# A change to a kernel

A Trainium2 kernel in raw Bass. Each change is traced through the code before it is run; then its result is given, and at the end why.

## The inputs

From the reference program:

~~~python
kernel_name = 'mk_dlrm_tower_d1_rec_r8_2b71e3'
~~~

The reference program's inputs, by name, type and shape:

~~~text
r_dense_features: float32 [2048, 128]
ids: int32 [2048, 26]
tbl_0: float32 [1000, 128]
tbl_1: float32 [1000, 128]
tbl_2: float32 [125000, 128]
tbl_3: float32 [1250, 128]
tbl_4: float32 [1000, 128]
tbl_5: float32 [12500, 128]
tbl_6: float32 [12500, 128]
tbl_7: float32 [12500, 128]
tbl_8: float32 [1000, 128]
tbl_9: float32 [1000, 128]
tbl_10: float32 [1000, 128]
tbl_11: float32 [12500, 128]
tbl_12: float32 [1000, 128]
tbl_13: float32 [1250, 128]
tbl_14: float32 [12500, 128]
tbl_15: float32 [12500, 128]
tbl_16: float32 [1000, 128]
tbl_17: float32 [1250, 128]
tbl_18: float32 [12500, 128]
tbl_19: float32 [1000, 128]
tbl_20: float32 [12500, 128]
tbl_21: float32 [1000, 128]
tbl_22: float32 [12500, 128]
tbl_23: float32 [1250, 128]
tbl_24: float32 [1000, 128]
tbl_25: float32 [1000, 128]
W_top1: float32 [607, 512]
b_top1: float32 [512]
W_top2: float32 [512, 256]
b_top2: float32 [256]
W_top3: float32 [256, 1]
~~~

## The kernel

This version passes the check below.

~~~python
import concourse.bass as bass
from concourse import mybir
from concourse.alu_op_type import AluOpType as ALU
from contextlib import ExitStack
import itertools
B, F, D = 2048, 26, 128
ROWS = [1000, 1000, 125000, 1250, 1000, 12500, 12500, 12500, 1000, 1000, 1000, 12500, 1000,
        1250, 12500, 12500, 1000, 1250, 12500, 1000, 12500, 1000, 12500, 1250, 1000, 1000]
N1, N2 = 512, 256
P = 128
NF = F + 1
SMALL = min(ROWS)
LOOKUPS = (12, 12, 11, 11)
NO = min(LOOKUPS)
ONEHOT = [f for f in range(F) if ROWS[f] == SMALL][:max(LOOKUPS)]
GATHERED = [f for f in range(F) if f not in ONEHOT]
CH = 256
TILES = CH // P
NCH = B // CH
BOTH = 2 * CH
NPAIR = NCH // 2
Q = 4
NI = NF
QS = CH // Q
PACK = 2
TILE = P // (Q // PACK)
ALONE = len(GATHERED) // 2
UNITS = 2 * ALONE + 1
UNIT = [GATHERED[2 * u:2 * u + 2] for u in range(ALONE)]
ODD = ONEHOT[NO]
RING = 6
RPP = 8
TP = SMALL // RPP
PARTS = 4
PROWS = RPP // PARTS
PLACES = 3
IDSLOTS = 6
RAWS = 8
GPU = 8
GUNITS = QS // GPU
NJ = NF - 1
PAIRS = NF * (NF - 1) // 2
DIST = NF // 2
ZC = -(-PAIRS // P)
ZR = PAIRS // ZC
ZI = ZR // DIST
LAYER2 = 4
EXTRA = (LOOKUPS[0] + 2, LOOKUPS[0] + 3)
HALF = RPP * D // 2
WARM = 24
FIRST = ("i0 a0 b0 i1 s1 l0 c0 i2 s2 l1 c1 i3 s3 r0 l2 c2 i4 s4 r1 l3 c3 i5 s5 r2 l4 c4 s6 i6 r3 l5 c5 s7 i7 r4 "
         "l6 c6 s8 i8 r5 l7 c7 s9 i9 r6 f l8 c8 s10 i10 l9 c9 s11 i11 r8 l10 c10 j0 l11 c11 r9 e0 e1 e2 e3 r10 j1 "
         "e4 e5 g j2 e6 e7 r11 j3 j4 j5")
SECOND = ("l0 q12 l1 q13 l2 l3 q14 d0 d1 d2 d3 d4 d5 d6 c0 d7 c1 c2 c3 r0 o0 o1 o2 r1 o3 r2 o4 i6 "
          "l4 c4 r3 i7 l5 c5 r4 i8 l6 c6 r5 l7 c7 i9 l8 c8 r6 i10 f l9 c9 i11 l10 c10 r8 l11 c11 r9 "
          "j0 m0 g m1 e0 e1 r10 e2 e3 e4 e5 e6 e7 r11 m2 j1 r12 m3 j2 j3 m4 r13 j4 j5")
LEAD = "l1 r0 o0 o1 r1 d0 d1 d2 d3 d4 d5 d6 c0 d7 c1 r2 o2 r3 o3 o4 r4 "
THIRD = ("l0 q14 " + LEAD + "l2 c2 l3 c3 r5 i6 l4 c4 r6 i7 l5 c5 i8 r7 f l6 c6 i9 l7 c7 r8 i10 l8 c8 r9 l9 c9 l10 c10 "
         "r10 j0 m0 g m1 r11 e0 e1 e2 e3 r12 e4 e5 e6 e7 r13 m2 j1 m3 r14 j2 j3 m4 j4 j5")
LAST = ("l0 " + LEAD + "l2 c2 l3 c3 r5 i6 l4 c4 r6 i7 l5 c5 i8 r7 f l6 c6 i9 l7 c7 r8 i10 l8 c8 r9 l9 c9 r10 g l10 c10 "
        "r11 m0 m1 r12 e0 e1 e2 e3 e4 e5 e6 e7")
TAIL = "k2 q13 k3 k4 q14 d0 d1 d2 d3 d4 d5 d6 d7 o0 o1 o2 o3 o4 m0 m1 m2 m3 m4"
ORDER = [FIRST, SECOND, THIRD, LAST, TAIL]
WEIGHT_DMAS = ZC + 6
DMA = 16
def steps(order):
    return [(step[0], int(step[1:] or 0)) for step in order.split()]
def looked(j):
    return sum(LOOKUPS[:j])
def has_odd(j):
    return LOOKUPS[j] == NO
def unit_no(j, u):
    return UNITS * j - sum(not has_odd(i) for i in range(j)) + u - (not has_odd(j) and u > ALONE)
def pair(row):
    i, d = divmod(row, DIST)
    if i == NF - 1:
        return NJ - DIST + d, NF - 1
    i, j = divmod(i * (NJ + 1) + d + 1, NJ)
    return min(i, j), max(i, j)
assert sorted(pair(row) for row in range(PAIRS)) == [(a, b) for a in range(NF) for b in range(a + 1, NF)]
Z_DMAS = ZC + 2
def dlrm_tower(nc, dense_t, dense_f, idx, ids_t, tables, w1, b1, w2, b2, w3, y):
    fp32, fp32r, i32, i16 = mybir.dt.float32, mybir.dt.float32r, mybir.dt.int32, mybir.dt.int16
    ACT = mybir.ActivationFunctionType
    dots_dram = nc.dram_tensor("dots_scratch", (2, NI * (NJ + 1), CH), fp32, kind="Internal").ap()
    ctx = ExitStack()
    with ctx:
        def sb(name, shape, dt):
            return ctx.enter_context(nc.sbuf_tensor(name, shape, dt))
        def ps(name, shape, dt):
            return ctx.enter_context(nc.psum_tensor(name, shape, dt))
        def sem(name):
            return ctx.enter_context(nc.semaphore(name))
        feat = sb("feat", [P, 2, CH, NF], fp32)
        table_hi = sb("table_hi", [P, NO + 1, RPP * D], fp32r)
        table_lo = sb("table_lo", [P, NO + 1, RPP * D], fp32r)
        onehot = sb("onehot", [P, PLACES, PROWS, BOTH], fp32r)
        ids_bc = sb("ids_bc", [P, IDSLOTS, BOTH], i16)
        rows = sb("rows", [P, RING, 2, TILES, D], fp32)
        dense_sb = sb("dense_sb", [P, CH], fp32)
        idx_sb = sb("idx_sb", [P, 2, UNITS * 2 * TILES], i32)
        dots = sb("dots", [P, PACK * NJ * QS], fp32)
        zt = sb("zt", [P, ZC + 1, CH], fp32)
        w1_sb = sb("w1_sb", [P, ZC + 1, N1], fp32)
        w2_sb = sb("w2_sb", [P, N1 // P, N2], fp32)
        w3_sb = sb("w3_sb", [P, N2], fp32)
        b1_sb = sb("b1_sb", [P, N1 // P], fp32)
        b2_sb = sb("b2_sb", [P, N2], fp32)
        h1 = sb("h1", [P, N1 // P, CH], fp32)
        h2 = sb("h2", [P, TILES, N2], fp32)
        y_sb = sb("y_sb", [P, B // P], fp32)
        row_i = sb("row_i", [P, 1], i32)
        row_f = sb("row_f", [P, 1], fp32)
        ident = sb("ident", [P, P], fp32)
        diag = h1[:, 2, 0:P].bitcast(i32)
        w1_dense2 = h1[:, 0:2, :].rearrange("p a b -> p (a b)")
        def raw_table(u):
            slot = u % RAWS
            if slot < 3:
                return dots[:, slot * RPP * D:(slot + 1) * RPP * D]
            if slot == 3:
                return zt[:].rearrange("p c b -> p (c b)")
            if slot == 4:
                return h1[:].rearrange("p c b -> p (c b)")
            if slot == 7:
                return w2_sb[:].rearrange("p c n -> p (c n)")
            return w1_sb[:, 2 * (slot - 5):2 * (slot - 4), :].rearrange("p c n -> p (c n)")
        tr_ps = ps("tr_ps", [P, 2, 2, CH], fp32)
        oh_ps = ps("oh_ps", [P, 2, BOTH], fp32)
        dot_ps = ps("dot_ps", [P, 2, 512], fp32)
        mlp_ps = ps("mlp_ps", [P, 2, 512], fp32)
        idx_loaded = [sem(f"idx_loaded{p}") for p in range(2)]
        ids_loaded = [sem(f"ids_loaded{s}") for s in range(IDSLOTS)]
        rows_loaded = [sem(f"rows_loaded{s}") for s in range(RING)]
        dense_loaded = sem("dense_loaded")
        table_loaded = [sem(f"table_loaded{u}") for u in range(NO + 1)]
        dense_out = sem("dense_out")
        weights_loaded = sem("weights_loaded")
        iotas_made = sem("iotas_made")
        ids_shifted = sem("ids_shifted")
        row_f_made = sem("row_f_made")
        ident_made = sem("ident_made")
        warmed = sem("warmed")
        half_loaded = sem("half_loaded")
        half_hi_made = sem("half_hi_made")
        half_lo_made = sem("half_lo_made")
        hi_made = sem("hi_made")
        lo_made = sem("lo_made")
        w1_summed = sem("w1_summed")
        onehot_made = sem("onehot_made")
        onehot_read = sem("onehot_read")
        transposed = sem("transposed")
        transposed_out = sem("transposed_out")
        looked_up_out = sem("looked_up_out")
        dots_done = sem("dots_done")
        dots_out_act = sem("dots_out_act")
        dots_out_dve = sem("dots_out_dve")
        dots_stored = sem("dots_stored")
        last_stored = sem("last_stored")
        z_loaded = [sem(f"z_loaded{p}") for p in range(2)]
        l1_done = sem("l1_done")
        h1_made = sem("h1_made")
        l2_done = sem("l2_done")
        h2_made = sem("h2_made")
        y_made = sem("y_made")
        y_stored = sem("y_stored")
        def onehot_part(m, part):
            return onehot[0:TP, (PARTS * m + part) % PLACES]
        def lookup_out(m):
            if m in EXTRA:
                return mlp_ps[:, EXTRA.index(m), :]
            return oh_ps[:, m % 2, :]
        def feat_view(par, fs):
            v = feat[:, par].rearrange("p b f -> p f b")
            return v[:, fs[0] + 1:fs[-1] + 2:max(fs[-1] - fs[0], 1)]
        def unit_view(u):
            if u == ALONE:
                return feat[:, :, :, ODD + 1]
            return feat_view(int(u > ALONE), UNIT[u % (ALONE + 1)])
        def spare(a, b):
            return feat[:, 0].rearrange("p b f -> p (b f)")[:, a:b]
        def z_of(n):
            if n >= NCH - 2:
                z = n - (NCH - 2)
                return spare(z * (ZC + 1) * CH, (z + 1) * (ZC + 1) * CH).rearrange("p (c b) -> p c b", b=CH)
            return zt[:]
        def dots_of(n):
            if n == NCH - 1:
                return spare(2 * (ZC + 1) * CH, 2 * (ZC + 1) * CH + PACK * NJ * QS)
            return dots[:]
        def dot_rows(t):
            return slice(TILE * t, TILE * t + PACK * NI)
        def dot_copy(n, v, t):
            dst = dots_of(n)[dot_rows(t)].rearrange("p (x g) -> p x g", g=QS)[:, :, v * GPU:(v + 1) * GPU]
            src = dot_ps[dot_rows(t), v % 2, 0:GPU * PACK * NJ].rearrange("p (g x) -> p x g", g=GPU)
            return dst, src
        def store_quarter(engine, n, q):
            products = dots_dram[n % 2, 0:NI * NJ, :].rearrange("(i j) b -> i j b", j=NJ)
            row = TILE * (q // PACK) + NI * (q % PACK)
            own = dots_of(n)[row:row + NI].rearrange("p (k j g) -> p k j g", k=PACK, j=NJ)
            engine.dma_start(products[:, :, q * QS:(q + 1) * QS], own[:, q % PACK]
                             ).then_inc(last_stored if n == NCH - 1 else dots_stored, DMA)
        block = ctx.enter_context(nc.Block())
        @block.sync
        def _(sp):
            def load_idx(j):
                if j >= 2:
                    sp.wait_ge(transposed, unit_no(j - 1, 0))
                sp.dma_start(idx_sb[:, j % 2, :], idx[j]).then_inc(idx_loaded[j % 2], DMA)
            def load_ids(m):
                if m >= IDSLOTS:
                    sp.wait_ge(onehot_made, PARTS * (m - IDSLOTS + 1))
                sp.dma_start(ids_bc[:, m % IDSLOTS, :], ids_t[m]).then_inc(ids_loaded[m % IDSLOTS], DMA)
            def load_dense(n):
                if n:
                    sp.wait_ge(dense_out, n)
                sp.dma_start(dense_sb[:], dense_f[n]).then_inc(dense_loaded, DMA)
            def load_first_table():
                raw = raw_table(0)
                src = tables[ONEHOT[0]].rearrange("(r c) d -> r (c d)", c=RPP)
                for half in range(2):
                    cs = slice(half * HALF, (half + 1) * HALF)
                    loaded = table_loaded[0] if half else half_loaded
                    sp.dma_start(raw[0:120, cs], src[0:120, cs]).then_inc(loaded, DMA)
                    sp.dma_start(raw[120:TP, cs], src[120:TP, cs]).then_inc(loaded, DMA)
            def load_table(u):
                raw = raw_table(u)
                src = tables[ONEHOT[u]].rearrange("(r c) d -> r (c d)", c=RPP)
                if u >= RAWS:
                    sp.wait_ge(lo_made, u - RAWS + 1)
                if u == 4:
                    sp.wait_ge(ident_made, 1)
                sp.dma_start(raw[0:120], src[0:120]).then_inc(table_loaded[u], DMA)
                sp.dma_start(raw[120:TP], src[120:TP]).then_inc(table_loaded[u], DMA)
            def store_products(n):
                sp.wait_ge(dots_out_act, GUNITS * (n + 1))
                sp.wait_ge(dots_out_dve, GUNITS * (n + 1))
                for q in range(Q if n < NCH - 1 else Q // 2):
                    store_quarter(sp, n, q)
            def make_z(n):
                z = z_of(n)
                loaded = z_loaded[n % 2]
                if 0 < n < NCH - 2:
                    sp.wait_ge(l1_done, N1 // P * n)
                sp.dma_start(z[:, ZC, :], dense_t[n]).then_inc(loaded, DMA)
                if n == NCH - 1:
                    sp.wait_ge(last_stored, Q * DMA)
                else:
                    sp.wait_ge(dots_stored, Q * DMA * (n + 1))
                for c in range(ZC):
                    i0, m = c * ZI, min(ZI, NF - 1 - c * ZI)
                    runs = dots_dram[n % 2, i0 * (NJ + 1) + 1:(i0 + m) * (NJ + 1) + 1, :]
                    sp.dma_start(z[0:m * DIST, c, :],
                                 runs.rearrange("(i d) b -> i d b", d=NJ + 1)[:, 0:DIST, :]
                                 ).then_inc(loaded, DMA)
                sp.dma_start(z[ZR - DIST:ZR, ZC - 1, :], dots_dram[n % 2, NI * NJ - DIST:NI * NJ, :]
                             ).then_inc(loaded, DMA)
            load_idx(0)
            load_first_table()
            for u in range(1, IDSLOTS):
                load_ids(u)
                load_table(u)
            for u in range(IDSLOTS, RAWS):
                load_table(u)
            load_dense(0)
            load_idx(1)
            for u in range(RAWS, NO + 1):
                load_table(u)
                load_ids(u - RAWS + IDSLOTS)
            for u in range(NO + 1 - RAWS + IDSLOTS, NO + 1):
                load_ids(u)
            load_dense(1)
            for u in range(3):
                load_ids(looked(1) + u)
            sp.wait_ge(lo_made, RAWS)
            for c in range(ZC):
                sp.dma_start(w1_sb[0:ZR, c, :], w1[D + c * ZR:D + (c + 1) * ZR, :]).then_inc(weights_loaded, DMA)
            sp.dma_start(w1_sb[:, ZC, :], w1[0:D, :]).then_inc(weights_loaded, DMA)
            sp.dma_start(w1_dense2, w1[D + PAIRS:, :]).then_inc(weights_loaded, DMA)
            sp.dma_start(w2_sb[:], w2.rearrange("(c p) n -> p c n", p=P)).then_inc(weights_loaded, DMA)
            sp.dma_start(w3_sb[:], w3.broadcast_to([P, N2])).then_inc(weights_loaded, DMA)
            sp.dma_start(b1_sb[:], b1).then_inc(weights_loaded, DMA)
            sp.dma_start(b2_sb[:], b2.broadcast_to([P, N2])).then_inc(weights_loaded, DMA)
            for j in range(NPAIR):
                n = 2 * j
                if j:
                    store_products(n - 1)
                    for u in range(IDSLOTS, NO - 2):
                        load_ids(looked(j) + u)
                    make_z(n - 1)
                    for u in range(NO - 2, LOOKUPS[j]):
                        load_ids(looked(j) + u)
                    load_dense(n + 1)
                if j < NPAIR - 1:
                    for u in range(0 if j else 3, IDSLOTS):
                        load_ids(looked(j + 1) + u)
                store_products(n)
                make_z(n)
                if j < NPAIR - 1:
                    load_dense(n + 2)
                if j < NPAIR - 2:
                    load_idx(j + 2)
            store_products(NCH - 1)
            make_z(NCH - 1)
            sp.wait_ge(y_made, TILES * NCH)
            sp.dma_start(y, y_sb[:]).then_inc(y_stored, DMA)
            sp.wait_ge(y_stored, DMA)
        @block.gpsimd
        def _(pool):
            nc.gpsimd.iota(row_i[:], [[1, 1]], base=0, channel_multiplier=-RPP)
            nc.gpsimd.iota(diag, [[1, P]], base=0, channel_multiplier=-1).then_inc(iotas_made, 1)
            for j, u in itertools.product(range(NPAIR), range(UNITS)):
                if u == ALONE and not has_odd(j):
                    continue
                i = unit_no(j, u)
                if u == 0:
                    pool.wait_ge(idx_loaded[j % 2], DMA * (j // 2 + 1))
                if i >= RING:
                    pool.wait_ge(transposed, i - RING + 1)
                for k in range(2):
                    f = ODD if u == ALONE else UNIT[u % (ALONE + 1)][k]
                    for t in range(TILES):
                        x = (2 * u + k) * TILES + t
                        nc.gpsimd.indirect_dma_start(
                            rows[:, i % RING, k, t, :], None, tables[f],
                            bass.IndirectOffsetOnAxis(ap=idx_sb[:, j % 2, x:x + 1], axis=0),
                        ).then_inc(rows_loaded[i % RING], DMA)
        @block.scalar
        def _(act):
            def split_first_hi(half):
                cs = slice(half * HALF, (half + 1) * HALF)
                act.wait_ge(table_loaded[0] if half else half_loaded, 2 * DMA)
                nc.scalar.activation(table_hi[0:TP, 0, cs], raw_table(0)[0:TP, cs], ACT.Copy
                                     ).then_inc(hi_made if half else half_hi_made, 1)
            def split_hi(u):
                act.wait_ge(table_loaded[u], 2 * DMA)
                nc.scalar.activation(table_hi[0:TP, u, :], raw_table(u)[0:TP], ACT.Copy).then_inc(hi_made, 1)
            def shift_ids(m):
                act.wait_ge(ids_loaded[m % IDSLOTS], DMA * (m // IDSLOTS + 1))
                ids = ids_bc[:, m % IDSLOTS, :]
                nc.scalar.activation(ids, ids, ACT.Identity, bias=row_f[:, 0:1]).then_inc(ids_shifted, 1)
            def dense_to_feat(n):
                act.wait_ge(dense_loaded, DMA * (n + 1))
                nc.scalar.activation(feat_view(n % 2, [-1])[:, 0], dense_sb[:], ACT.Copy).then_inc(dense_out, 1)
            def transposed_to_feat(j, u):
                i = unit_no(j, u)
                act.wait_ge(transposed, i + 1)
                nc.scalar.activation(unit_view(u), tr_ps[:, i % 2], ACT.Copy).then_inc(transposed_out, 1)
            def looked_up_to_feat(j, u):
                m = looked(j) + u
                act.wait_ge(onehot_read, PARTS * (m + 1))
                if j:
                    act.wait_ge(dots_done, 2 * j * GUNITS)
                both = feat[:, :, :, ONEHOT[u] + 1]
                nc.scalar.activation(both, lookup_out(m).rearrange("p (c b) -> p c b", c=2), ACT.Copy
                                     ).then_inc(looked_up_out, 1)
            def dots_to_sbuf(n, v):
                act.wait_ge(dots_done, n * GUNITS + v + 1)
                if v == 0 and 0 < n < NCH - 1:
                    act.wait_ge(dots_stored, Q * DMA * n)
                nc.scalar.activation(*dot_copy(n, v, 0), ACT.Copy).then_inc(dots_out_act, 1)
            def relu1(n, x):
                if n == 0 and x == 0:
                    act.wait_ge(weights_loaded, WEIGHT_DMAS * DMA)
                    act.wait_ge(w1_summed, 1)
                act.wait_ge(l1_done, n * (N1 // P) + x + 1)
                nc.scalar.activation(h1[:, x, :], mlp_ps[:, x % 2, 0:CH], ACT.Relu,
                                     bias=b1_sb[:, x:x + 1]).then_inc(h1_made, 1)
            act.dma_start(ids_bc[:, 0, :], ids_t[0]).then_inc(ids_loaded[0], DMA)
            act.wait_ge(iotas_made, 1)
            nc.scalar.activation(row_f[:], row_i[:], ACT.Copy).then_inc(row_f_made, 1)
            act.wait_ge(row_f_made, 1)
            for j in range(NPAIR + 1):
                n = 2 * j
                for kind, x in steps(ORDER[j]):
                    if kind == "i":
                        shift_ids(looked(j) + x)
                    if kind == "j":
                        shift_ids(looked(j + 1) + x)
                    if kind in "ab":
                        split_first_hi("ab".index(kind))
                    if kind == "s":
                        split_hi(x)
                    if kind == "c":
                        looked_up_to_feat(j, x)
                    if kind == "r":
                        transposed_to_feat(j, x)
                    if kind == "q":
                        transposed_to_feat(j - 1, x)
                    if kind == "f":
                        dense_to_feat(n)
                    if kind == "g":
                        dense_to_feat(n + 1)
                    if kind == "d":
                        dots_to_sbuf(n - 1, x)
                    if kind == "e":
                        dots_to_sbuf(n, x)
                    if kind in "kom" and x < LAYER2:
                        relu1(n - 3 + "kom".index(kind), x)
                    if kind == "d" and n == NCH and x == GUNITS - 1:
                        act.wait_ge(dots_out_act, GUNITS * NCH)
                        act.wait_ge(dots_out_dve, GUNITS * NCH)
                        for q in range(Q // 2, Q):
                            store_quarter(act, NCH - 1, q)
        @block.vector
        def _(dve):
            dve.wait_ge(iotas_made, 1)
            nc.vector.tensor_scalar(ident[:], diag, 0.0, None, ALU.is_equal).then_inc(ident_made, 1)
            def split_first_lo(half):
                cs = slice(half * HALF, (half + 1) * HALF)
                dve.wait_ge(hi_made if half else half_hi_made, 1)
                nc.vector.tensor_tensor(table_lo[0:TP, 0, cs], raw_table(0)[0:TP, cs],
                                        table_hi[0:TP, 0, cs].bitcast(fp32), ALU.subtract
                                        ).then_inc(lo_made if half else half_lo_made, 1)
            def split_lo(u):
                dve.wait_ge(hi_made, u + 1)
                nc.vector.tensor_tensor(table_lo[0:TP, u, :], raw_table(u)[0:TP],
                                        table_hi[0:TP, u, :].bitcast(fp32), ALU.subtract).then_inc(lo_made, 1)
            def make_part(m, part):
                if part == 0:
                    dve.wait_ge(ids_shifted, m + 1)
                if PARTS * m + part >= PLACES:
                    dve.wait_ge(onehot_read, PARTS * m + part + 1 - PLACES)
                for c in range(PROWS):
                    last = nc.vector.tensor_scalar(onehot_part(m, part)[:, c, :], ids_bc[0:TP, m % IDSLOTS, :],
                                                   float(part * PROWS + c), None, ALU.is_equal)
                last.then_inc(onehot_made, 1)
            def dots_to_sbuf(n):
                for v in range(GUNITS):
                    dve.wait_ge(dots_done, n * GUNITS + v + 1)
                    if v == 0 and 0 < n < NCH - 1:
                        dve.wait_ge(dots_stored, Q * DMA * n)
                    nc.vector.tensor_copy(*dot_copy(n, v, 1)).then_inc(dots_out_dve, 1)
            def layer3(n):
                if n:
                    dve.wait_ge(y_made, n * TILES)
                for t in range(TILES):
                    dve.wait_ge(l2_done, n * TILES + t + 1)
                    nc.vector.tensor_tensor(h2[:, t, :], mlp_ps[:, t, 0:N2], b2_sb[:], ALU.add).then_inc(h2_made, 1)
                for t in range(TILES):
                    dve.wait_ge(h2_made, n * TILES + t + 1)
                    nc.vector.scalar_tensor_tensor(h2[:, t, :], h2[:, t, :], 0.0, w3_sb[:], ALU.max, ALU.mult,
                                                   accum_out=y_sb[:, n * TILES + t:n * TILES + t + 1]
                                                   ).then_inc(y_made, 1)
            make_part(0, 0)
            split_first_lo(0)
            make_part(0, 1)
            split_first_lo(1)
            make_part(0, 2)
            make_part(0, 3)
            for u in range(1, NO + 1):
                split_lo(u)
                for part in range(PARTS):
                    make_part(u, part)
            for j in range(NPAIR):
                n = 2 * j
                lead = PARTS * (4 if j == 1 else 2)
                if j:
                    for i in range(PLACES, lead + PLACES):
                        make_part(looked(j) + i // PARTS, i % PARTS)
                    dots_to_sbuf(n - 1)
                    layer3(n - 2)
                    for i in range(lead + PLACES, LOOKUPS[j] * PARTS):
                        make_part(looked(j) + i // PARTS, i % PARTS)
                if j < NPAIR - 1:
                    for i in range(PLACES):
                        make_part(looked(j + 1) + i // PARTS, i % PARTS)
                dots_to_sbuf(n)
                if j == 0:
                    dve.wait_ge(weights_loaded, WEIGHT_DMAS * DMA)
                    nc.vector.tensor_tensor(w1_sb[:, ZC, :], w1_sb[:, ZC, :], w1_dense2, ALU.add
                                            ).then_inc(w1_summed, 1)
                elif j < NPAIR - 1:
                    layer3(n - 1)
            layer3(NCH - 3)
            dots_to_sbuf(NCH - 1)
            for n in range(NCH - 2, NCH):
                layer3(n)
        @block.tensor
        def _(pe):
            def transposes(j, u):
                i = unit_no(j, u)
                pe.wait_ge(rows_loaded[i % RING], DMA * TILES * 2 * (i // RING + 1))
                if i == 0:
                    pe.wait_ge(ident_made, 1)
                if i >= 2:
                    pe.wait_ge(transposed_out, i - 1)
                for k in range(2):
                    for t in range(TILES):
                        last = nc.tensor.transpose(tr_ps[:, i % 2, k, t * P:(t + 1) * P], rows[:, i % RING, k, t, :],
                                                   ident[:])
                last.then_inc(transposed, 1)
            def lookup(j, u):
                m = looked(j) + u
                if m == 0:
                    pe.wait_ge(half_hi_made, 1)
                    pe.wait_ge(half_lo_made, 1)
                elif j == 0:
                    pe.wait_ge(hi_made, u + 1)
                    pe.wait_ge(lo_made, u + 1)
                if m in EXTRA:
                    pe.wait_ge(warmed, 1)
                elif m >= 2:
                    pe.wait_ge(looked_up_out, m - 1 - 2 * (m - 2 in EXTRA))
                for part in range(PARTS):
                    if m == 0 and part == PARTS // 2:
                        pe.wait_ge(hi_made, 1)
                        pe.wait_ge(lo_made, 1)
                    pe.wait_ge(onehot_made, PARTS * m + part + 1)
                    for table in (table_hi, table_lo):
                        for c in range(PROWS):
                            row = part * PROWS + c
                            last = nc.tensor.matmul(lookup_out(m), table[0:TP, u, row * D:(row + 1) * D],
                                                    onehot_part(m, part)[:, c, :],
                                                    start=(table is table_hi and row == 0),
                                                    stop=(table is table_lo and row == RPP - 1))
                    last.then_inc(onehot_read, 1)
            def dot_products(n, v):
                if v == 0:
                    pe.wait_ge(transposed_out, unit_no(n // 2, UNITS if n % 2 else ALONE + has_odd(n // 2)))
                    pe.wait_ge(looked_up_out, looked(n // 2 + 1))
                    pe.wait_ge(dense_out, n + 1)
                if n or v >= 2:
                    pe.wait_ge(dots_out_act, n * GUNITS + v - 1)
                    pe.wait_ge(dots_out_dve, n * GUNITS + v - 1)
                for gi in range(GPU):
                    for t in range(Q // PACK):
                        b0 = Q * (v * GPU + gi) + PACK * t
                        batches = feat[:, n % 2, b0:b0 + PACK, :]
                        last = nc.tensor.matmul(dot_ps[dot_rows(t), v % 2, gi * PACK * NJ:(gi + 1) * PACK * NJ],
                                                batches.rearrange("p q f -> p (q f)"),
                                                batches[:, :, 0:NJ],
                                                start=True, stop=True)
                last.then_inc(dots_done, 1)
            def layer1(n, x):
                if x == 0:
                    pe.wait_ge(z_loaded[n % 2], DMA * Z_DMAS * (n // 2 + 1))
                    if n == 0:
                        pe.wait_ge(weights_loaded, WEIGHT_DMAS * DMA)
                        pe.wait_ge(w1_summed, 1)
                        pe.wait_ge(looked_up_out, EXTRA[-1] + 1)
                if x < 2 and n:
                    pe.wait_ge(h2_made, n * TILES - 1 + x)
                if x >= 2:
                    pe.wait_ge(h1_made, n * (N1 // P) + x - 1)
                for c in range(ZC + 1):
                    m = ZR if c < ZC else P
                    last = nc.tensor.matmul(mlp_ps[:, x % 2, 0:CH], w1_sb[0:m, c, x * P:(x + 1) * P],
                                            z_of(n)[0:m, c, :], start=(c == 0), stop=(c == ZC))
                last.then_inc(l1_done, 1)
            def layer2(n):
                for t in range(TILES):
                    for c in range(N1 // P):
                        if t == 0 and c in (0, N1 // P - 1):
                            pe.wait_ge(h1_made, (N1 // P) * (n + 1) - (c == 0))
                        last = nc.tensor.matmul(mlp_ps[:, t, 0:N2], h1[:, c, t * P:(t + 1) * P],
                                                w2_sb[:, c, :], start=(c == 0), stop=(c == N1 // P - 1))
                    last.then_inc(l2_done, 1)
            pe.wait_ge(ident_made, 1)
            for i in range(WARM):
                last = nc.tensor.transpose(mlp_ps[:, i % 2, 0:P], ident[:], ident[:])
            last.then_inc(warmed, 1)
            for j in range(NPAIR + 1):
                n = 2 * j
                for kind, x in steps(ORDER[j]):
                    if kind == "l":
                        lookup(j, x)
                    if kind == "r":
                        transposes(j, x)
                    if kind == "q":
                        transposes(j - 1, x)
                    if kind == "d":
                        dot_products(n - 1, x)
                    if kind == "e":
                        dot_products(n, x)
                    if kind in "kom" and x < LAYER2:
                        layer1(n - 3 + "kom".index(kind), x)
                    if kind in "kom" and x == LAYER2:
                        layer2(n - 3 + "kom".index(kind))
def kernel(**inputs):
    import numpy as np
    import concourse.bacc as bacc
    from concourse.bass_utils import run_bass_kernel_spmd
    nc = bacc.Bacc("TRN2", target_bir_lowering=False, num_devices=1, dynamic_dma_scratch_size=4096)
    ids = np.ascontiguousarray(inputs["ids"])
    dense = np.asarray(inputs["r_dense_features"])
    ids16 = ids.view(np.int16).reshape(B, F, -1)[:, :, 0]
    def grouped(a):
        return a.reshape(Q, QS, -1).transpose(1, 0, 2).reshape(CH, -1)
    def rows_of(n, fs):
        return grouped(ids[n * CH:(n + 1) * CH, fs]).reshape(TILES, P, -1).transpose(1, 2, 0).reshape(P, -1)
    idx = np.stack([np.concatenate([rows_of(n, GATHERED), rows_of(n, [ODD]), rows_of(n + 1, [ODD]),
                                    rows_of(n + 1, GATHERED)], 1) for n in range(0, NCH, 2)])
    looked_up = np.concatenate([np.concatenate([grouped(ids16[n * CH:(n + 1) * CH, ONEHOT[:LOOKUPS[n // 2]]]).T
                                                for n in (2 * j, 2 * j + 1)], 1) for j in range(NPAIR)])
    looked_up = np.repeat(looked_up[:, None], P, 1)
    place = {ab: row for row, ab in enumerate((a, b) for a in range(NF) for b in range(a + 1, NF))}
    order = np.r_[0:D, [D + place[pair(row)] for row in range(PAIRS)], D + PAIRS:2 * D + PAIRS]
    arrays = {
        "dense_t": dense.reshape(NCH, CH, D).transpose(0, 2, 1),
        "dense_f": np.stack([grouped(dense[n * CH:(n + 1) * CH]).T for n in range(NCH)]),
        "idx": idx,
        "ids_t": looked_up,
    }
    for f in range(F):
        arrays[f"tbl_{f}"] = inputs[f"tbl_{f}"]
    arrays["W_top1"], arrays["W_top2"] = np.asarray(inputs["W_top1"])[order], inputs["W_top2"]
    arrays["b_top1"] = np.asarray(inputs["b_top1"]).reshape(-1, P).T
    for name in ("b_top2", "W_top3"):
        arrays[name] = np.asarray(inputs[name]).reshape(1, N2)
    arrays = {name: np.ascontiguousarray(a) for name, a in arrays.items()}
    aps = {name: nc.dram_tensor(name + "_dram", a.shape, mybir.dt.from_np(a.dtype), kind="ExternalInput").ap()
           for name, a in arrays.items()}
    y = nc.dram_tensor("y_dram", (P, B // P), mybir.dt.float32, kind="ExternalOutput").ap()
    dlrm_tower(nc, aps["dense_t"], aps["dense_f"], aps["idx"], aps["ids_t"], [aps[f"tbl_{f}"] for f in range(F)],
               aps["W_top1"], aps["b_top1"], aps["W_top2"], aps["b_top2"], aps["W_top3"], y)
    r = run_bass_kernel_spmd(nc, [{name + "_dram": a for name, a in arrays.items()}], core_ids=[0])
    return r.results[0]["y_dram"].T.reshape(B, 1)
~~~

## The check

Each version is built for the chip and then run in the instruction-level simulator with its race detector on. The run must end, and the outputs must be finite and agree with the reference within bounds. A version can fail by a data race, a semaphore race, a deadlock, NaN or inf, wrong values, a read of memory that it has not written, or a refusal by the build. The simulator fills memory that was never written with NaN and refuses most reads of bytes that still belong to an earlier tile.

## Change 1, to the kernel above

~~~diff
--- before.py
+++ after.py
@@ -10,7 +10,7 @@
 P = 128
 NF = F + 1
 SMALL = min(ROWS)
-LOOKUPS = (12, 12, 11, 11)
+LOOKUPS = (12, 11, 11, 11)
 NO = min(LOOKUPS)
 ONEHOT = [f for f in range(F) if ROWS[f] == SMALL][:max(LOOKUPS)]
 GATHERED = [f for f in range(F) if f not in ONEHOT]
@@ -52,15 +52,17 @@
          "l6 c6 s8 i8 r5 l7 c7 s9 i9 r6 f l8 c8 s10 i10 l9 c9 s11 i11 r8 l10 c10 j0 l11 c11 r9 e0 e1 e2 e3 r10 j1 "
          "e4 e5 g j2 e6 e7 r11 j3 j4 j5")
 SECOND = ("l0 q12 l1 q13 l2 l3 q14 d0 d1 d2 d3 d4 d5 d6 c0 d7 c1 c2 c3 r0 o0 o1 o2 r1 o3 r2 o4 i6 "
-          "l4 c4 r3 i7 l5 c5 r4 i8 l6 c6 r5 l7 c7 i9 l8 c8 r6 i10 f l9 c9 i11 l10 c10 r8 l11 c11 r9 "
-          "j0 m0 g m1 e0 e1 r10 e2 e3 e4 e5 e6 e7 r11 m2 j1 r12 m3 j2 j3 m4 r13 j4 j5")
-LEAD = "l1 r0 o0 o1 r1 d0 d1 d2 d3 d4 d5 d6 c0 d7 c1 r2 o2 r3 o3 o4 r4 "
-THIRD = ("l0 q14 " + LEAD + "l2 c2 l3 c3 r5 i6 l4 c4 r6 i7 l5 c5 i8 r7 f l6 c6 i9 l7 c7 r8 i10 l8 c8 r9 l9 c9 l10 c10 "
-         "r10 j0 m0 g m1 r11 e0 e1 e2 e3 r12 e4 e5 e6 e7 r13 m2 j1 m3 r14 j2 j3 m4 j4 j5")
-LAST = ("l0 " + LEAD + "l2 c2 l3 c3 r5 i6 l4 c4 r6 i7 l5 c5 i8 r7 f l6 c6 i9 l7 c7 r8 i10 l8 c8 r9 l9 c9 r10 g l10 c10 "
-        "r11 m0 m1 r12 e0 e1 e2 e3 e4 e5 e6 e7")
-TAIL = "k2 q13 k3 k4 q14 d0 d1 d2 d3 d4 d5 d6 d7 o0 o1 o2 o3 o4 m0 m1 m2 m3 m4"
+          "l4 c4 r3 i7 l5 c5 r4 i8 l6 c6 r5 l7 c7 i9 l8 c8 r6 i10 f l9 c9 r7 l10 c10 r8 "
+          "j0 m0 g m1 e0 e1 e2 e3 r9 e4 e5 e6 e7 r10 m2 j1 m3 j2 r11 m4 j3 r12 j4 j5")
+THIRD = ("l0 l1 q13 o0 o1 q14 d0 d1 d2 d3 d4 d5 d6 c0 d7 c1 r0 o2 o3 r1 o4 r2 "
+         "l2 c2 r3 i6 l3 c3 i7 l4 c4 r4 i8 l5 c5 r5 l6 c6 i9 r6 l7 c7 i10 f l8 c8 r7 l9 c9 r8 l10 c10 r9 "
+         "j0 m0 g m1 e0 e1 r10 e2 e3 e4 e5 e6 e7 r11 m2 j1 r12 m3 j2 j3 m4 r13 j4 j5")
+LAST = ("l0 l1 q14 o0 o1 r0 d0 d1 d2 d3 d4 d5 d6 c0 d7 c1 r1 o2 o3 r2 o4 r3 "
+        "l2 c2 l3 c3 r4 i6 l4 c4 r5 i7 l5 c5 i8 r6 l6 c6 i9 r7 f l7 c7 i10 l8 c8 r8 l9 c9 r9 g l10 c10 r10 "
+        "m0 m1 e0 e1 e2 e3 r11 e4 e5 e6 e7 r12")
+TAIL = "k2 k3 q13 k4 q14 d0 d1 d2 d3 d4 d5 d6 d7 o0 o1 o2 o3 o4 m0 m1 m2 m3 m4"
 ORDER = [FIRST, SECOND, THIRD, LAST, TAIL]
+SHARED = [(0, UNITS - 1), (NPAIR - 1, UNITS - 1)]
 WEIGHT_DMAS = ZC + 6
 DMA = 16
 def steps(order):
@@ -151,6 +153,7 @@
         onehot_read = sem("onehot_read")
         transposed = sem("transposed")
         transposed_out = sem("transposed_out")
+        shared_out = sem("shared_out")
         looked_up_out = sem("looked_up_out")
         dots_done = sem("dots_done")
         dots_out_act = sem("dots_out_act")
@@ -345,7 +348,8 @@
             def transposed_to_feat(j, u):
                 i = unit_no(j, u)
                 act.wait_ge(transposed, i + 1)
-                nc.scalar.activation(unit_view(u), tr_ps[:, i % 2], ACT.Copy).then_inc(transposed_out, 1)
+                ks = slice(0, 1 if (j, u) in SHARED else 2)
+                nc.scalar.activation(unit_view(u)[:, ks], tr_ps[:, i % 2, ks], ACT.Copy).then_inc(transposed_out, 1)
             def looked_up_to_feat(j, u):
                 m = looked(j) + u
                 act.wait_ge(onehot_read, PARTS * (m + 1))
@@ -425,6 +429,10 @@
                     last = nc.vector.tensor_scalar(onehot_part(m, part)[:, c, :], ids_bc[0:TP, m % IDSLOTS, :],
                                                    float(part * PROWS + c), None, ALU.is_equal)
                 last.then_inc(onehot_made, 1)
+            def shared_to_feat(j, u):
+                i = unit_no(j, u)
+                dve.wait_ge(transposed, i + 1)
+                nc.vector.tensor_copy(unit_view(u)[:, 1], tr_ps[:, i % 2, 1]).then_inc(shared_out, 1)
             def dots_to_sbuf(n):
                 for v in range(GUNITS):
                     dve.wait_ge(dots_done, n * GUNITS + v + 1)
@@ -458,6 +466,8 @@
                 if j:
                     for i in range(PLACES, lead + PLACES):
                         make_part(looked(j) + i // PARTS, i % PARTS)
+                    if j == 1:
+                        shared_to_feat(*SHARED[0])
                     dots_to_sbuf(n - 1)
                     layer3(n - 2)
                     for i in range(lead + PLACES, LOOKUPS[j] * PARTS):
@@ -473,6 +483,7 @@
                 elif j < NPAIR - 1:
                     layer3(n - 1)
             layer3(NCH - 3)
+            shared_to_feat(*SHARED[1])
             dots_to_sbuf(NCH - 1)
             for n in range(NCH - 2, NCH):
                 layer3(n)
@@ -485,6 +496,8 @@
                     pe.wait_ge(ident_made, 1)
                 if i >= 2:
                     pe.wait_ge(transposed_out, i - 1)
+                if i - 2 == unit_no(*SHARED[0]):
+                    pe.wait_ge(shared_out, 1)
                 for k in range(2):
                     for t in range(TILES):
                         last = nc.tensor.transpose(tr_ps[:, i % 2, k, t * P:(t + 1) * P], rows[:, i % RING, k, t, :],
@@ -518,6 +531,8 @@
             def dot_products(n, v):
                 if v == 0:
                     pe.wait_ge(transposed_out, unit_no(n // 2, UNITS if n % 2 else ALONE + has_odd(n // 2)))
+                    if (n // 2, UNITS - 1) in SHARED and n % 2:
+                        pe.wait_ge(shared_out, SHARED.index((n // 2, UNITS - 1)) + 1)
                     pe.wait_ge(looked_up_out, looked(n // 2 + 1))
                     pe.wait_ge(dense_out, n + 1)
                 if n or v >= 2:
~~~

### Trace

1. The diff, in order.
- `LOOKUPS` becomes (12, 11, 11, 11), so pair 1 gathers `ODD` too; `looked` and `unit_no` shift.
- SECOND, THIRD, LAST and TAIL are rewritten; `SHARED` = [(0,14), (3,14)].
- New semaphore `shared_out`.
- ACT `transposed_to_feat` copies only k=0 for a shared unit.
- DVE `shared_to_feat` copies k=1 from `tr_ps` to `feat`, called at j==1 before `dots_to_sbuf(1)`, and after `layer3(5)`.
- PE waits on `shared_out` in `transposes` and `dot_products`.

2. Numbers. `NO`=11, `ALONE`=7, `UNITS`=15, and only pair 0 lacks the odd unit. Units: pair 0 is 0..13, pair 1 14..28, pair 2 29..43, pair 3 44..58. `looked` gives 0, 12, 23, 34, 45. `unit_no(0,14)`=13 and `unit_no(3,14)`=58. The host builds `looked_up` from the same `LOOKUPS`, and `idx` always carries the odd columns, so the data matches.

3. Are the order strings complete? FIRST has r0–r6 and r8–r11, SECOND q12–q14 and r0–r12, THIRD q13 q14 and r0–r13, LAST q14 and r0–r12, TAIL q13 q14. Every unit appears once, in increasing number. Each new order has l0–l10, c0–c10, i6–i10, one f and eight d and e. Layer groups: o and m are whole in SECOND and THIRD; LAST has o0–o4, m0, m1 and TAIL supplies k2–k4, then o and m. Nothing is dropped.

4. Do lookups keep their PSUM order? `EXTRA` is still (14, 15), pair 1's u=2, 3. For m=16, `pe.wait_ge(looked_up_out, m - 1 - 2 * (m - 2 in EXTRA))` asks 13, so m=12 has left the same bank of `oh_ps`; m=18 asks 17. Both closed.

5. Could DVE stall against PE? At j=1 `lead`=16, so DVE makes parts up to index 18; that one needs `onehot_read` through l3, and l3 precedes q14 and d0 in SECOND. At j=2, 3 `lead`=8 covers l0 and l1, exactly those before d0. Afterwards `layer3(n - 2)` waits for o4, which PE issues before l4 (SECOND) or l2 (THIRD, LAST), whose missing last part follows on DVE. `shared_to_feat(0,14)` waits `transposed` 14, incremented by q14, itself needing `transposed_out` 12 from ACT's q12. No cycle. In TAIL, k4 feeds `layer3(5)`, then q14 brings `transposed` to 59; d0 asks `transposed_out` 59 and `shared_out` 2. DVE increments the latter before `dots_to_sbuf(7)`.

6. Do SP loads still feed these orders? In pair 1, ids m=18..20 are issued before `make_z(1)`, 21 and 22 after; `make_z(1)` asks `l1_done` 4, met by o3 before l4. THIRD's o0 needs `make_z(2)`, asking `l1_done` 8 from SECOND's m3; LAST's o0 needs `make_z(4)`, asking 16 from THIRD's m3. `load_idx(2)` asks `transposed` 14 (SECOND's q14), and `load_idx(3)` asks 29 (THIRD's q14). None depends on a later SP command, so these progress.

7. Is `feat` overwritten early? In LAST r0 comes before d0, but unit u=0 writes parity 0, last read by dots 4 in THIRD. The Trainium skill's TensorE page states that matmuls complete in program order, so the r0 transpose's increment implies those reads ended. r1 and the two-parity unit follow d7. The c copies also ask `dots_done`. For the shared halves, ACT writes feature `UNIT[6][0]` and DVE `UNIT[6][1]`, disjoint columns of parity 1; the dot waits cover both. Closed.

8. Do the new operands fit? `unit_view(14)[:, 0:1]` and `tr_ps[:, 1, 0:1]` are both [128,1,256]; the DVE forms are [128,256]. One fp32 PSUM input and an SBUF output are legal for VectorE. Units 13 and 58 use slots 1 and 0.

9. Who may overwrite the source? Unit 15 reuses slot 1: `i - 2 == unit_no(*SHARED[0])` holds at i=15, adding `shared_out` 1 to `transposed_out` 14. Unit 58 has no successor. The PE-against-DVE hazard is closed.

10. Do ACT and DVE meet on one bank? `tr_ps` is [128, 2, 2, 256] fp32: each k half is 1024 B, and `tr_ps[:, i % 2]` is 2048 B, exactly one bank. The PSUM tensors total eight banks, two each. So for unit 13, ACT reads bytes 0..1023 and DVE bytes 1024..2047 of the same bank, over all 128 partitions and therefore all four quadrants.

11. Does anything order those two reads? ACT has `act.wait_ge(transposed, i + 1)`; DVE has `dve.wait_ge(transposed, i + 1)`, the same increment. DVE never waits for `transposed_out` there, and ACT never waits for `shared_out`. Before the DVE copy, DVE's latest waits concern `onehot_read` of l3 (or `l2_done` and `h2_made` in the tail), none of which depends on ACT's q14 copy. After ACT's copy comes d0, whose `dots_done` waits for both, so nothing acts in between. The pair is unordered both times.

12. Is read against read harmless? The Trainium skill's PSUM page says it is not: ScalarE and VectorE reading one bank × quadrant together raise PSUM_COLLISION even at disjoint columns, with colliding reads returning wrong data. By contrast `dot_copy` puts ACT on rows 0..53 and DVE on 64..117, different quadrants, so its simultaneous reads are allowed. The split by k has no such separation.

13. Overlap in time is also likely. After l3 DVE finishes the last part it may make, while PE runs four short transposes; then both engines copy 256 columns. In the tail ACT can begin at q14 while DVE completes `layer3(5)`, so overlap there depends on the schedule.

14. Weighing: counts, orders, slot reuse and feature-write ordering close. The remaining fault is the unordered ACT and DVE access to one PSUM bank on every partition, first at unit 13 and again at unit 58. The forecast is a bank conflict reported as a race, with some doubt over whether a read-read pair is reported when the copies miss each other in time.

Verdict before the run: it fails with a data race (chance of passing: 27 in 100).

### Result

The version failed with a data race.

~~~text
PsumBankConflict: PSUM bank conflict (core 0): Activation READ(tr_ps) and the earlier DVE READ(tr_ps) both use PSUM bank 1, partitions 0-31, and nothing orders them: the earlier instruction is DVE instruction #158 and engine Activation is only synchronized with DVE instructions through #151.
Prior Instruction I-1915 : DVE TensorCopy wait:S[transposed]>=14 out=[dt.float32@feat_set+6936:[[13824, 128], [27, 256]]] in=[dt.float32@tr_ps_set+768:[[1024, 128], [1, 256]]]  update:S[shared_out]++1
Current Instruction I-1207 : ACT Activation wait:S[transposed]>=14 out=[dt.float32@feat_set+6935:[[13824, 128], [27, 256]]] in=[dt.float32@tr_ps_set+512:[[1024, 128], [1, 256]], 0, 1, 0] func=ActivationFunctionType.Copy  update:S[transposed_out]++1
~~~

## Trying a fix

Steps 10 and 11 found it: DVE instruction #158 and the Activation READ(tr_ps) both wait for `transposed` >= 14, in PSUM bank 1, at unit 13. DVE must wait for `transposed_out`; this keeps the column split, so ACT still copies only k=0. Unit 58 uses the same line.

~~~diff
--- before.py
+++ after.py
@@ -432,5 +432,5 @@
             def shared_to_feat(j, u):
                 i = unit_no(j, u)
-                dve.wait_ge(transposed, i + 1)
+                dve.wait_ge(transposed_out, i + 1)
                 nc.vector.tensor_copy(unit_view(u)[:, 1], tr_ps[:, i % 2, 1]).then_inc(shared_out, 1)
             def dots_to_sbuf(n):
~~~

Counts 14 and 59 of `transposed_out` come from ACT's own halves, which already waited for PE, so both DVE reads follow them. ACT reaches either copy without needing the later DVE work, so no cycle is added. PE still waits for `shared_out` before unit 15. What remains is a fault in the rewritten orders that the early stop hid; the traced counts make that unlikely. Chance of passing: 84 in 100.

The patched version passed the check.

The run confirms that making DVE wait for ACT's copy closes the fault, at unit 13 and unit 58 alike, since both calls use the changed line; it also shows no second fault behind the first. The patched version was not run on a chip. This cures the fault and keeps the split by k, but gives up the overlap of the two copies within a shared unit. No other printed place needs mending.

## Why change 1 failed

The rule that decides the case is in the Trainium skill's PSUM page: two engines must not access one bank × 32-partition quadrant at once, reads included, disjoint columns too.

Before the change ACT was the only reader of `tr_ps`, and the waits for `transposed` and `transposed_out` kept it and PE apart.

A chip would be harmed where the copies overlap: the page reports PSUM_COLLISION (status 1004) and wrong data for ScalarE reads against VectorE reads.

The trace in hindsight. The forecast was right. Steps 10 to 12 decided it.

Step 3 is false in "Each new order has l0–l10, c0–c10, i6–i10, one f and eight d and e": TAIL, also rewritten, has eight d but no l, c, i, f or e. Nothing rests on it.

The result settles the doubt of steps 13 and 14. The checker reports a read-read pair because nothing orders it, so the copies need not be shown to meet in time.

The second site, unit 58 in bank 0, has the same form. The failing version's run stopped before it; the patched version ran through it, with DVE waiting for `transposed_out` 59.

To carry over. When a copy out of PSUM is divided between ScalarE and VectorE, check that the halves lie in different banks or different 32-partition quadrants, or that one engine waits for the other; disjoint columns of one bank are not enough, even for reads.
